# A change to a kernel

A Trainium2 kernel in raw Bass. Each change is traced through the code before it is run; then its result is given, and at the end why.

## The inputs

The reference program's inputs, by name, type and shape:

~~~text
x: float32 [16, 256, 256]
ctx_1024: float32 [16, 77, 256]
L0_xattn_sa_norm_w: float32 [256]
L0_xattn_sa_wq: float32 [256, 256]
L0_xattn_sa_wk: float32 [256, 256]
L0_xattn_sa_wv: float32 [256, 256]
L0_xattn_sa_wo: float32 [256, 256]
L0_xattn_ca_norm_w: float32 [256]
L0_xattn_ca_wq: float32 [256, 256]
L0_xattn_ca_wk: float32 [256, 256]
L0_xattn_ca_wv: float32 [256, 256]
L0_xattn_ca_wo: float32 [256, 256]
L0_xattn_mlp_norm_w: float32 [256]
L0_xattn_w_gate: float32 [256, 1024]
L0_xattn_w_up: float32 [256, 1024]
L0_xattn_w_down: float32 [1024, 256]
L1_xattn_norm1_w: float32 [256]
L1_xattn_norm1_b: float32 [256]
L1_xattn_norm2_w: float32 [256]
L1_xattn_norm2_b: float32 [256]
L1_xattn_norm3_w: float32 [256]
L1_xattn_norm3_b: float32 [256]
L1_xattn_gamma1: float32 [256]
L1_xattn_gamma2: float32 [256]
L1_xattn_fc1_w: float32 [4, 256]
L1_xattn_fc1_b: float32 [4]
L1_xattn_fc2_w: float32 [256, 4]
L1_xattn_fc2_b: float32 [256]
~~~

## The kernel

This version passes the check below. Parts that the changes do not touch are left out, as marked.

~~~python
from contextlib import ExitStack
import concourse.bass as bass
from concourse import mybir
F32 = mybir.dt.float32
F32R = mybir.dt.float32r
ALU = mybir.AluOpType
ACT = mybir.ActivationFunctionType
AX_X = mybir.AxisListType.X
P = 128
B, T, D = 16, 256, 256
SKV = 77
SKV2 = SKV + 1
NH, HD = 16, 16
INNER = 1024
FC = 4
C = D // P
QT = T // P
M = INNER // P
PAIRS = 4
# ... lines 20 to 22 left out
L1_SCALE = D ** -0.5
PARTS = ((0, 0), (0, 1), (1, 0))
# ... lines 25 to 64 stand in the diff
    def at(self, n, j):
        return n * self.per + j
def not_first(n):
    return not isinstance(n, int) or n > 0
def build(nc, x, ctx, w, vecs, norm_w, fc1t, fc1b, fc2t, fc2b, out):
    st = ExitStack()
    with st:
        def sb(name, shape, dt=F32):
            return st.enter_context(nc.sbuf_tensor(name, shape, dt))
        def sem(name):
            return st.enter_context(nc.semaphore(name))
        def sig(name, per):
            return Signal(sem(name), per)
        wt = {n: [sb(f"{n}_{p}", [P, C, D], F32R) for p in ("hi", "lo")] for n in ATTN_W}
        for n in ("gate", "up"):
            wt[n] = [sb(f"{n}_{p}", [P, C, INNER], F32R) for p in ("hi", "lo")]
        wt["down"] = [sb(f"down_{p}", [P, M, D], F32R) for p in ("hi", "lo")]
# ... lines 82 to 84 left out
        bc = sb("bc", [P, len(ROWS), D])
        fc1t_sb = sb("fc1t_sb", [P, C, FC])
# ... lines 87 to 97 stand in the diff
        h2 = sb("h2", [P, QT, D])
        ss = {t: sb(f"{t}_sumsq", [P, QT]) for t in NORM_AT}
# ... lines 100 to 103 left out
        hT_a = [sb(f"hT_a_{p}", [P, C, T], F32R) for p in ("hi", "lo")]
        hT_m = [sb(f"hT_m_{p}", [P, C, T], F32R) for p in ("hi", "lo")]
        cT = [sb(f"cT_{p}", [P, C, SKV2], F32R) for p in ("hi", "lo")]
# ... lines 107 to 127 stand in the diff
        o_sb = sb("o_sb", [P, QT, D])
        row_of = lambda k: buf[k // QT][0:1, k % QT, :]
# ... lines 130 to 135 left out
        nXT = sb("nXT", [P, C, SKV])
# ... lines 137 to 139 left out
        lsum = sb("lsum", [P, QT])
        lrec = sb("lrec", [P, QT])
# ... lines 142 to 153 stand in the diff
        s_small = sem("small_loaded")
        N_SMALL = 5 + len(ROWS) // QT
        s_whi = sem("weights_hi")
        s_wlo = sem("weights_lo")
        s_cz = sem("const_zeroed")
        s_cset = sem("const_set")
        s_vset = sem("const_vector_set")
# ... lines 161 to 166 left out
        S = {}
        for t in ("sa", "ca", "mlp"):
            for k, per in (("ss", QT), ("ms", 1), ("rstd", 1), ("xn", QT), ("T", 1), ("hi", C), ("lo", C)):
# ... lines 170 to 182 stand in the diff
                       ("sp2", QT), ("srec", 1), ("p2Tmm", 1), ("p2T", 1), ("pv2", 1), ("t1", QT), ("t2", QT),
                       ("t3", QT), ("o", QT)):
# ... lines 185 to 192 left out
            return probs[:].rearrange("p g i h t -> p (g i h t)")[:, STAGE_COL[k]:STAGE_COL[k] + cols]
        def freed(name):
# ... lines 195 to 209 stand in the diff
            return mring[M_FILLS.index(name) % 2]
        SPLIT = {t: (hT_m if t == "mlp" else hT_a) for t in NORM_AT}
# ... lines 212 to 217 left out
                eng.wait_ge(S[{"ca": "sa", "mlp": "ca"}[tag], "res"].sem, S[{"ca": "sa", "mlp": "ca"}[tag], "res"].at(n, 1))
        def norm_tile(tag):
            return mring_tile("mT") if tag == "mlp" else ring_tile((tag, "T"))[:, 0, :]
# ... lines 221 to 223 left out
            tiles = QT if tag == "sa" else 1
            return k // (2 * tiles), (k // 2) % tiles, 2 * (k % 2), k // 2
# ... lines 226 to 243 stand in the diff
            x_v = x.rearrange("b (q p) d -> b p q d", p=P)
            o_v = out.rearrange("b (q p) d -> b p q d", p=P)
            sp.dma_start(x_sb[:], x_v[0]).then_inc(x_in.sem, 16)
            sp.dma_start(normw[:].rearrange("p n c -> p (n c)"), norm_w).then_inc(s_small, 16)
# ... lines 248 to 259 left out
            def load_x(n, *_):
                if not_first(n):
                    sp.wait_ge(S["sa", "res"].sem, S["sa", "res"].at(n - 1, 1))
                sp.dma_start(x_sb[:], x_v[n]).then_inc(x_in.sem, 16)
                if not_first(n):
                    sp.wait_ge(S["cTmm"].sem, S["cTmm"].at(n - 1, 1))
                sp.dma_start(ctx_sb[:], ctx[n]).then_inc(c_in.sem, 16)
            def load_ctx_l(n):
                if not_first(n):
                    sp.wait_ge(S["nXTmm"].sem, S["nXTmm"].at(n - 1, 1))
                sp.dma_start(ctx_l[:, 0, :], ctx[n]).then_inc(cl_in.sem, 16)
# ... lines 271 to 307 stand in the diff
            def normalised(n, tag, c):
                pool.wait_ge(S[tag, "athi"].sem, S[tag, "athi"].at(n, c + 1))
# ... lines 310 to 316 stand in the diff
                nc.gpsimd.tensor_tensor(rs[tag][:], ve[tag][:], half_neg[0:r, 0:tiles], ALU.pow).then_inc(S[tag, "rs"].sem, 1)
            def lncen(n, tag):
# ... lines 319 to 325 left out
            def out_(n):
# ... lines 327 to 334 left out
                for q in range(QT):
# ... lines 336 to 342 stand in the diff
            for k, n in enumerate(W_ORDER):
                act.wait_ge(s_w[n], 16)
                nc.scalar.activation(wt[n][0][:].rearrange("p c n -> p (c n)"), stage_of(k), ACT.Copy).then_inc(s_whi, 1)
# ... lines 346 to 350 left out
            def norm(n, tag):
# ... lines 352 to 356 left out
                act.wait_ge(S[tag, "T"].sem, S[tag, "T"].at(n, 1))
# ... lines 358 to 360 left out
                                         scale=normw[:, NORM_AT[tag], c:c + 1]).then_inc(S[tag, "hi"].sem, 1)
            def ctx_transposed(n, tag):
                act.wait_ge(S["cTmm"].sem, S["cTmm"].at(n, 1))
                ps = ring_tile(("ca", "cT"))[:, 0, 0:C * SKV].rearrange("p (c t) -> p c t", c=C)
                nc.scalar.activation(cT[0][:, :, 0:SKV], ps, ACT.Copy).then_inc(S["cThi"].sem, 1)
            def qk(n, tag):
                act.wait_ge(S[tag, "qkmm"].sem, S[tag, "qkmm"].at(n, 1))
                ps = ring_tile((tag, "qk"))
                kw = T if tag == "sa" else SKV2
                nc.scalar.activation(qT[0][:], ps[:, 0, :].rearrange("p (c t) -> p c t", c=C), ACT.Copy).then_inc(S[tag, "qkhi"].sem, 1)
                nc.scalar.activation(kT[0][:, :, 0:kw], ps[:, 1, 0:C * kw].rearrange("p (c t) -> p c t", c=C), ACT.Copy).then_inc(S[tag, "qkhi"].sem, 1)
            def v(n, tag):
                act.wait_ge(S[tag, "vmm"].sem, S[tag, "vmm"].at(n, 1))
                rows_, tiles = (P, QT) if tag == "sa" else (SKV, 1)
                ps = ring_tile((tag, "v"))[0:rows_, 0, 0:tiles * D].rearrange("p (k s h d) -> p k s h d", k=tiles, h=2, d=HD)
                vv = vz[0:rows_, 0:tiles].rearrange("p k (s h) e -> p k s h e", h=2)
                for half in range(2):
                    nc.scalar.activation(vv[:, :, :, half, half * HD:(half + 1) * HD], ps[:, :, :, half, :], ACT.Copy).then_inc(S[tag, "vz"].sem, 1)
            def pack(n, tag, c):
# ... lines 380 to 385 stand in the diff
                if k % 2 == 0:
                    if g >= GRANULES:
                        act.wait_ge(S[tag, "pv"].sem, S[tag, "pv"].at(n, g - GRANULES + 1))
                    elif tag == "ca":
                        act.wait_ge(S["sa", "pv"].sem, S["sa", "pv"].at(n, 4 - GRANULES + g + 1))
                    else:
                        if not_first(n):
                            act.wait_ge(S["ca", "pv"].sem, S["ca", "pv"].at(n - 1, 2 - GRANULES + g + 1))
                rows_ = P if tag == "sa" else SKV
                nc.scalar.activation(granule(g, tag)[0:rows_, i0:i0 + 2, :, :].rearrange("p i h t -> p h i t"),
                                     ring_tile((tag, "E", k))[0:rows_].rearrange("p h (i t) -> p h i t", t=T),
                                     ACT.Exp, scale=HEAD_SCALE).then_inc(S[tag, "exp"].sem, 1)
            def normalised(n, tag, c):
                act.wait_ge(S[tag, "at"].sem, S[tag, "at"].at(n, c + 1))
                nc.scalar.activation(atT[0][:, c, :], at[:, c, :], ACT.Copy).then_inc(S[tag, "athi"].sem, 1)
            def gu(n, m):
                act.wait_ge(S["gu"].sem, S["gu"].at(n, m + 1))
                if m >= 2:
# ... lines 404 to 410 stand in the diff
                    nc.scalar.activation(dst, mring_tile(fill)[0:rows_, 0:cols], ACT.Copy).then_inc(S[done].sem, 1)
                return f
            def sc(n):
                act.wait_ge(S["lnm"].sem, S["lnm"].at(n, 1))
                for q in range(QT):
                    nc.scalar.activation(lp[:, q, :], mring_tile("sc")[:, q * SKV:(q + 1) * SKV], ACT.Exp,
                                         bias=lnm[:, q:q + 1], scale=L1_SCALE, accum_out=lsum[:, q:q + 1]).then_inc(S["lp"].sem, 1)
                nc.scalar.activation(xf[:], mring_tile("sc")[0:SKV, QT * SKV:QT * SKV + FC], ACT.Copy).then_inc(S["xf"].sem, 1)
            def h4(n):
                act.wait_ge(S["h4"].sem, S["h4"].at(n, 1))
                nc.scalar.activation(g5[0:FC, :], mring_tile("h4")[0:FC, 0:T], ACT.Gelu, bias=fc1b_sb[:, 0:1]).then_inc(S["g5"].sem, 1)
            def s2(n):
                act.wait_ge(S["snm"].sem, S["snm"].at(n, 1))
                for q in range(QT):
# ... lines 425 to 431 stand in the diff
                      "f2": evacuate("f2", "cross", "f2", flat(cross), P, QT * D),
                      "nCT": evacuate("nCTmm", "nCT", "nCT", flat(nCT), P, C * T), "s2": s2,
# ... lines 434 to 449 stand in the diff
                dve.wait_ge(s_whi, k + 1)
                hi, lo = (t[:].rearrange("p c n -> p (c n)") for t in wt[n])
                nc.vector.tensor_tensor(lo, stage_of(k), hi.bitcast(F32), ALU.subtract).then_inc(s_wlo, 1)
            def norm(n, tag):
                dve.wait_ge(S[tag, "ss"].sem, S[tag, "ss"].at(n, QT))
                nc.vector.tensor_scalar(ms[tag][:], ss[tag][:], 1.0 / D, RMS_EPS, ALU.mult, ALU.add).then_inc(S[tag, "ms"].sem, 1)
            def xn(n, tag):
# ... lines 457 to 459 left out
                    nc.vector.tensor_scalar(XN[tag][:, q, :], NORM_SRC[tag][:, q, :], rstd[tag][:, q:q + 1], None, ALU.mult).then_inc(S[tag, "xn"].sem, 1)
            def transposed(n, tag):
                dve.wait_ge(S[tag, "hi"].sem, S[tag, "hi"].at(n, C))
# ... lines 463 to 466 left out
                                                   op0=ALU.mult, op1=ALU.subtract).then_inc(S[tag, "lo"].sem, 1)
            def ctx_transposed(n, tag):
                dve.wait_ge(S["cThi"].sem, S["cThi"].at(n, 1))
                ps = ring_tile(("ca", "cT"))[:, 0, 0:C * SKV].rearrange("p (c t) -> p c t", c=C)
                nc.vector.tensor_tensor(cT[1][:, :, 0:SKV], ps, cT[0][:, :, 0:SKV].bitcast(F32), ALU.subtract).then_inc(S["cTlo"].sem, 1)
            def qk(n, tag):
                ps = ring_tile((tag, "qk"))
                kw = T if tag == "sa" else SKV2
# ... lines 475 to 477 left out
                nc.vector.tensor_tensor(kT[1][:, :, 0:kw], ps[:, 1, 0:C * kw].rearrange("p (c t) -> p c t", c=C),
                                        kT[0][:, :, 0:kw].bitcast(F32), ALU.subtract).then_inc(S[tag, "qklo"].sem, 1)
            def pack(n, tag, c):
# ... lines 481 to 491 stand in the diff
                ps = ring_tile((tag, "S", k))
                if tag == "sa":
                    nc.vector.tensor_reduce(mx[:, c, :, 2 * i:2 * i + 2].rearrange("p q h -> p h q"),
                                            ps[:].rearrange("p h (q t) -> p h q t", t=T), AX_X, ALU.max).then_inc(S[tag, "mx"].sem, 1)
# ... lines 496 to 499 left out
                                                v, AX_X, ALU.max).then_inc(S[tag, "mx"].sem, 1)
            def maxsplit(n, tag, c):
                dve.wait_ge(S[tag, "mx"].sem, S[tag, "mx"].at(n, 4 * (c + 1)))
                for at0 in (0, 64):
                    nc.vector.tensor_scalar(nm[:, c, :, at0:at0 + 8].bitcast(F32R), mx[:, c, :, :], -1.0, None, ALU.mult).then_inc(S[tag, "nm"].sem, 1)
                for k, at0 in enumerate((0, 64)):
# ... lines 506 to 514 stand in the diff
                dve.wait_ge(S[tag, "rD"].sem, S[tag, "rD"].at(n, c + 1))
                nc.vector.tensor_tensor(at[:, c, :], od[:, 0, :], rD[:], ALU.mult).then_inc(S[tag, "at"].sem, 1)
# ... lines 517 to 522 stand in the diff
                ps = mring_tile(f"gu{m}")
                dve.wait_ge(S["tanh"].sem, S["tanh"].at(n, m + 1))
                nc.vector.scalar_tensor_tensor(out=hid[:, m % 2, :], in0=hid[:, m % 2, :], scalar=1.0, in1=ps[:, 0:T], op0=ALU.add, op1=ALU.mult).then_inc(S["ga"].sem, 1)
# ... lines 526 to 533 stand in the diff
                if tag == "nx":
                    dve.wait_ge(cl_in.sem, cl_in.at(n, 16))
                else:
                    dve.wait_ge(S[{"nf": "h3", "nc": "cross"}[tag]].sem, S[{"nf": "h3", "nc": "cross"}[tag]].at(n, 1))
                src = [LN_SRC[tag][:, q, :] for q in range(tiles)]
                for q in range(tiles):
                    nc.vector.bn_stats(stats[tag][:, q, :], src[q]).then_inc(S[tag, "st"].sem, 1)
                dve.wait_ge(S[tag, "st"].sem, S[tag, "st"].at(n, tiles))
# ... lines 542 to 546 left out
            def lncen(n, tag):
# ... lines 548 to 552 left out
            def sc(n):
                dve.wait_ge(S["scmm"].sem, S["scmm"].at(n, 1))
                nc.vector.tensor_reduce(lmx[:], mring_tile("sc")[:, 0:QT * SKV].rearrange("p (q t) -> p q t", q=QT), AX_X, ALU.max).then_inc(S["lmx"].sem, 1)
# ... lines 556 to 562 left out
            def s2(n):
                dve.wait_ge(S["s2"].sem, S["s2"].at(n, 1))
                nc.vector.tensor_reduce(smx[:], mring_tile("s2")[:].rearrange("p (q t) -> p q t", q=QT), AX_X, ALU.max).then_inc(S["smx"].sem, 1)
# ... lines 566 to 569 left out
            def pv2(n):
                dve.wait_ge(S["pv2"].sem, S["pv2"].at(n, 1))
                dve.wait_ge(S["srec"].sem, S["srec"].at(n, 1))
                for q in range(QT):
                    nc.vector.scalar_tensor_tensor(out=t1[:, q, :], in0=mring_tile("pv2")[:, q * D:(q + 1) * D], scalar=srec[:, q:q + 1],
                                                   in1=bc[:, 6, :], op0=ALU.mult, op1=ALU.mult).then_inc(S["t1"].sem, 1)
# ... lines 576 to 609 stand in the diff
                for k in range(total):
                    a, b = PARTS[k // chunks]
                    last = mm(outs, left(a, k % chunks), right(b, k % chunks), start=(k == 0), stop=(k == total - 1))
                return last
            def transposed(n, tag):
                pe.wait_ge(S[tag, "xn"].sem, S[tag, "xn"].at(n, QT))
# ... lines 616 to 619 left out
                last.then_inc(S[tag, "T"].sem, 1)
            def ctx_transposed(n, tag):
# ... lines 622 to 626 left out
            def qk(n, tag):
                pe.wait_ge(S[tag, "lo"].sem, S[tag, "lo"].at(n, C))
                if tag == "ca":
                    pe.wait_ge(S["cTlo"].sem, S["cTlo"].at(n, 1))
                ps = fill(n, (tag, "qk"))
                wq, wk = wt[f"{tag}_wq"], wt[f"{tag}_wk"]
                src, kw = (hT_a, T) if tag == "sa" else (cT, SKV2)
# ... lines 634 to 647 left out
            def pack(n, tag, c):
# ... lines 649 to 660 left out
                elif c == 0:
                    ps = fill(n, (tag, "pk", 0))
                    for cc in range(C):
                        for i in range(PAIRS):
                            for part in range(2):
                                last = mm(ps[:, cc, i * SKV2:(i + 1) * SKV2], sel[:, 2 + part, i, :], kT[part][:, cc, 0:SKV2], start=(part == 0), stop=(part == 1))
                    last.then_inc(S[tag, "pkmm"].sem, 1)
            def scores(n, tag, k):
                c, i0, pairs = pair_head(k, tag)
# ... lines 670 to 704 stand in the diff
                c, kt = g // tiles, g % tiles
                pe.wait_ge(S[tag, "exp"].sem, S[tag, "exp"].at(n, 2 * (g + 1)))
# ... lines 707 to 710 left out
                        pe.wait_ge(S[tag, "at"].sem, S[tag, "at"].at(n, 1))
                    elif tag == "sa":
                        if not_first(n):
                            pe.wait_ge(S["ca", "at"].sem, S["ca", "at"].at(n - 1, 2))
                    else:
                        pe.wait_ge(S["sa", "at"].sem, S["sa", "at"].at(n, 2))
# ... lines 717 to 724 left out
                last.then_inc(S[tag, "pv"].sem, 1)
            def wo(n, tag):
# ... lines 727 to 731 left out
                last.then_inc(S[tag, "wo"].sem, 1)
            def gu(n, m):
                if m == 0:
                    pe.wait_ge(S["mlp", "lo"].sem, S["mlp", "lo"].at(n, C))
                ps = mfill(n, f"gu{m}")
# ... lines 737 to 748 stand in the diff
                    for q in range(tiles):
                        at0 = (c * tiles + q) * rows_
                        last = nc.tensor.transpose(ps[:, at0:at0 + rows_], src[:, q, c * P:(c + 1) * P], ident[0:rows_, 0:rows_])
                last.then_inc(S[signal].sem, 1)
            def t_nF(n):
                pe.wait_ge(S["nf", "nrm"].sem, S["nf", "nrm"].at(n, QT))
                transposes(n, "nFT", "nFTmm", nF, QT, P, C)
            def t_nX(n):
                pe.wait_ge(S["nx", "nrm"].sem, S["nx", "nrm"].at(n, 1))
                transposes(n, "nXT", "nXTmm", ctx_l, 1, SKV, C)
            def sc(n):
                pe.wait_ge(S["nFT"].sem, S["nFT"].at(n, 1))
                pe.wait_ge(S["nXT"].sem, S["nXT"].at(n, 1))
# ... lines 762 to 768 left out
            def pT(n):
# ... lines 770 to 774 left out
            def h4(n):
# ... lines 776 to 778 left out
                mm(ps[0:FC, 0:T], xf[:], lpT[:], start=True, stop=True).then_inc(S["h4"].sem, 1)
            def f2(n):
                pe.wait_ge(S["g5"].sem, S["g5"].at(n, 1))
# ... lines 782 to 784 left out
                last.then_inc(S["f2"].sem, 1)
# ... lines 786 to 788 left out
            def s2(n):
                pe.wait_ge(S["nCT"].sem, S["nCT"].at(n, 1))
# ... lines 791 to 794 left out
                last.then_inc(S["s2"].sem, 1)
# ... lines 796 to 798 left out
            def pv2(n):
                pe.wait_ge(S["p2T"].sem, S["p2T"].at(n, 1))
                ps = mfill(n, "pv2")
                for q in range(QT):
                    for kt in range(QT):
# ... lines 804 to 810 stand in the diff
    import concourse.bacc as bacc
# ... lines 812 to 831 left out
~~~

## The check

Each version is built for the chip and then run in the instruction-level simulator with its race detector on. The run must end, and the outputs must be finite and agree with the reference within bounds. A version can fail by a data race, a semaphore race, a deadlock, NaN or inf, wrong values, a read of memory that it has not written, or a refusal by the build. The simulator fills memory that was never written with NaN and refuses most reads of bytes that still belong to an earlier tile.

## Change 1, to the kernel above

~~~diff
--- before.py
+++ after.py
@@ -25,40 +25,44 @@
 ATTN_W = ["sa_wq", "sa_wk", "sa_wv", "sa_wo", "ca_wq", "ca_wk", "ca_wv", "ca_wo"]
 ROWS = ["n1w", "n1b", "n2w", "n2b", "n3w", "n3b", "g1", "g2"]
 PREPARE = ("norm", "xn", "T", "qk", "v", "pack")
+L1_KINDS = ("lnstat", "lncen", "out", "nFT", "sc", "pT", "h4", "f2", "nCT", "s2", "p2T", "pv2")
 ITERATION = [
-    ("norm", "mlp"), ("S", "sa", 0), ("xn", "mlp"), ("S", "sa", 1), ("T", "mlp"), ("S", "sa", 2), ("S", "sa", 3), ("maxsplit", "sa", 0),
-    ("gu", 0), ("S", "sa", 4), ("maxT", "sa", 0), ("gu", 1), ("S", "sa", 5), ("gu", 2), ("S", "sa", 6), ("gu", 3),
-    ("S", "sa", 7), ("maxsplit", "sa", 1), ("gu", 4),
-    ("E", "sa", 0), ("maxT", "sa", 1), ("gu", 5), ("E", "sa", 1), ("E", "sa", 2), ("gu", 6), ("pv", "sa", 0), ("E", "sa", 3), ("E", "sa", 4), ("gu", 7),
-    ("pv", "sa", 1), ("at", "sa", 0), ("lnstat", "nx"), ("E", "sa", 5), ("E", "sa", 6), ("pv", "sa", 2), ("lncen", "nx"), ("E", "sa", 7),
-    ("nXT",), ("pv", "sa", 3), ("at", "sa", 1), ("dn",), ("wo", "sa"),
-    ("norm", "ca"), ("lnstat", "nf"), ("cT", "ca"), ("xn", "ca"), ("T", "ca"), ("lncen", "nf"), ("qk", "ca"), ("nFT",), ("v", "ca"),
-    ("sc",), ("pack", "ca", 0), ("norm", "sa"), ("pack", "ca", 1), ("pT",), ("xn", "sa"),
-    ("S", "ca", 0), ("S", "ca", 1), ("maxsplit", "ca", 0), ("h4",), ("S", "ca", 2), ("maxT", "ca", 0), ("S", "ca", 3), ("maxsplit", "ca", 1),
-    ("f2",), ("T", "sa"), ("E", "ca", 0), ("maxT", "ca", 1), ("E", "ca", 1), ("lnstat", "nc"), ("qk", "sa"), ("E", "ca", 2), ("pv", "ca", 0), ("lncen", "nc"),
-    ("at", "ca", 0), ("E", "ca", 3), ("nCT",), ("pv", "ca", 1), ("at", "ca", 1), ("v", "sa"), ("s2",), ("pack", "sa", 0),
-    ("wo", "ca"), ("p2T",), ("pack", "sa", 1), ("pv2",), ("out",),
+    ("norm", "mlp"), ("S", "sa", 0), ("lnstat", "nf"), ("xn", "mlp"), ("S", "sa", 1), ("lncen", "nf"), ("T", "mlp"), ("S", "sa", 2), ("nFT",),
+    ("gu", 0), ("S", "sa", 3), ("maxsplit", "sa", 0), ("gu", 1), ("S", "sa", 4), ("maxT", "sa", 0), ("dnp", 0), ("S", "sa", 5), ("E", "sa", 0), ("sc",),
+    ("gu", 2), ("E", "sa", 1), ("S", "sa", 6), ("dnp", 1), ("E", "sa", 2), ("pv", "sa", 0), ("S", "sa", 7), ("maxsplit", "sa", 1), ("pT",), ("gu", 3),
+    ("E", "sa", 3), ("maxT", "sa", 1), ("dnp", 2), ("pv", "sa", 1), ("at", "sa", 0), ("h4",), ("gu", 4), ("E", "sa", 4), ("E", "sa", 5), ("dnp", 3),
+    ("f2",), ("E", "sa", 6), ("pv", "sa", 2), ("gu", 5), ("lnstat", "nc"), ("E", "sa", 7), ("dnp", 4), ("lnstat", "nx"), ("pv", "sa", 3), ("at", "sa", 1),
+    ("lncen", "nc"), ("gu", 6), ("dnp", 5), ("nCT",), ("wo", "sa"),
+    ("norm", "ca"), ("cT", "ca"), ("gu", 7), ("dnp", 6), ("s2",), ("xn", "ca"), ("T", "ca"), ("dnp", 7), ("dn",), ("p2T",), ("qk", "ca"), ("v", "ca"), ("pv2",), ("out",),
+    ("pack", "ca", 0), ("norm", "sa"), ("pack", "ca", 1), ("lncen", "nx"), ("xn", "sa"), ("S", "ca", 0), ("T", "sa"), ("S", "ca", 1), ("maxsplit", "ca", 0), ("qk", "sa"),
+    ("S", "ca", 2), ("maxT", "ca", 0), ("S", "ca", 3), ("maxsplit", "ca", 1), ("E", "ca", 0), ("nXT",), ("maxT", "ca", 1), ("E", "ca", 1),
+    ("E", "ca", 2), ("pv", "ca", 0), ("at", "ca", 0), ("E", "ca", 3), ("pv", "ca", 1), ("at", "ca", 1), ("v", "sa"), ("pack", "sa", 0), ("wo", "ca"),
+    ("pack", "sa", 1),
 ]
+LAG = 2
 def track(step):
-    if step[-1] == "mlp" or step[0] in ("gu", "dn", "lnstat", "lncen", "out", "nFT", "nXT", "sc", "pT", "h4", "f2", "nCT", "s2", "p2T", "pv2"):
+    if step[-1] in ("mlp", "nx") or step[0] in ("gu", "dnp", "dn", "nXT"):
         return -1
+    if step[0] in L1_KINDS:
+        return -LAG
     return 1 if step[0] in PREPARE and step[1] == "sa" else 0
 def fills_of(step):
     if step[0] == "T" and step[1] == "mlp":
         return [], ["mT"]
     if step[0] in ("T", "qk", "v", "wo", "cT"):
         return [(step[1], step[0])], []
-    if step[0] in ("S", "E"):
+    if step[0] in ("S", "E", "maxT"):
         return [(step[1], step[0], step[2])], []
     if step[0] == "pack":
         _, tag, c = step
         return [(tag, "pq", c)] + ([(tag, "pk", c)] if tag == "sa" or c == 0 else []), []
     if step[0] == "gu":
         return [], [f"gu{step[1]}"]
-    return [], [step[0]] if step[0] in ("dn", "nFT", "nXT", "sc", "pT", "h4", "f2", "nCT", "s2", "p2T", "pv2") else []
+    return [], [step[0]] if step[0] in ("nFT", "nXT", "sc", "pT", "h4", "f2", "nCT", "s2", "p2T", "pv2") else []
 A_FILLS = [f for step in ITERATION for f in fills_of(step)[0]]
 M_FILLS = [f for step in ITERATION for f in fills_of(step)[1]]
 A_AHEAD = [track(step) for step in ITERATION for f in fills_of(step)[0]]
+M_AHEAD = [track(step) for step in ITERATION for f in fills_of(step)[1]]
 class Signal:
     def __init__(self, sem, per):
         self.sem, self.per = sem, per
@@ -87,11 +91,10 @@
         fc1b_sb = sb("fc1b_sb", [FC, 1])
         fc2_sb = sb("fc2_sb", [FC + 1, D])
         ident = sb("ident", [P, P])
-        ones_row = sb("ones_row", [1, P])
         half_neg = sb("half_neg", [P, QT])
         ones_pad = sb("ones_pad", [P, 2, 32])
         sel = sb("sel", [P, 4, PAIRS, P], F32R)
-        maxsel = sb("maxsel", [P, 8, 2], F32R)
+        key_sel = sb("key_sel", [P, PAIRS])
         x_sb = sb("x_sb", [P, QT, D])
         ctx_sb = sb("ctx_sb", [SKV, D])
         h1 = sb("h1", [P, QT, D])
@@ -107,21 +110,22 @@
         qT = [sb(f"qT_{p}", [P, C, T], F32R) for p in ("hi", "lo")]
         kT = [sb(f"kT_{p}", [P, C, T], F32R) for p in ("hi", "lo")]
         qpk = sb("qpk", [P, 2 * PAIRS, T], F32R)
-        kpk = sb("kpk", [P, 2 * PAIRS, T], F32R)
+        kpk = sb("kpk", [P, 2, 2 * PAIRS, T], F32R)
         vz = sb("vz", [P, QT, NH, 32])
         GRANULES = 2
         probs = sb("probs", [P, GRANULES, PAIRS, 2, T])
         mx = sb("mx", [P, C, QT, 8])
         nm = sb("nm", [P, C, QT, 80])
-        negT = sb("negT", [P, C, T], F32R)
         rD = sb("rD", [P, T])
         at = xn_a
         atT = [sb(f"atT_{p}", [P, C, T], F32R) for p in ("hi", "lo")]
         hid = sb("hid", [P, 2, T])
-        hidT = [sb(f"hidT_{p}", [P, M, T], F32R) for p in ("hi", "lo")]
+        HID = 3
+        hidT = [sb(f"hidT_{p}", [P, HID, T], F32R) for p in ("hi", "lo")]
         ctx_l = sb("ctx_l", [SKV, 1, D])
         buf = [sb(f"l1_buf{i}", [P, QT, D]) for i in range(5)]
-        h3 = cross = buf[0]
+        h3 = sb("h3", [P, QT, D])
+        cross = buf[0]
         nF, nC, sp2 = buf[1], buf[2], buf[3]
         t1 = buf[3]
         nFT = nCT = p2T = buf[4]
@@ -142,12 +146,13 @@
         lpT = sb("lpT", [SKV, T])
         xf = sb("xf", [SKV, FC])
         g5 = sb("g5", [FC + 1, T])
+        ones_row = g5[0:1, 0:P]
         smx = sb("smx", [P, QT])
         snm = sb("snm", [P, QT])
         ssum = sb("ssum", [P, QT])
         srec = sb("srec", [P, QT])
         ring = [st.enter_context(nc.psum_tensor(f"ring{i}", [P, 2, 512], F32)) for i in range(2)]
-        maxT_ps = st.enter_context(nc.psum_tensor("maxT_ps", [P, 512], F32))
+        down_ps = st.enter_context(nc.psum_tensor("down_ps", [P, QT, D], F32))
         od = st.enter_context(nc.psum_tensor("od", [P, 2, T], F32))
         mring = [st.enter_context(nc.psum_tensor(f"mring{i}", [P, 512], F32)) for i in range(2)]
         s_w = {n: sem(f"w_loaded_{n}") for n in W_ORDER}
@@ -170,13 +175,13 @@
                 S[t, k] = sig(f"{t}_{k}", per)
         for t, fills in (("sa", 8), ("ca", 4)):
             for k, per in (("qkmm", 1), ("qkhi", 2), ("qklo", 2), ("vmm", 1), ("vz", 2), ("pqmm", 2), ("pkmm", 2 if t == "sa" else 1),
-                           ("pq", 2), ("pk", 2 if t == "sa" else 1), ("S", fills), ("mx", 8), ("nm", 8),
-                           ("maxT", 2), ("negT", 2), ("E", fills), ("exp", fills), ("pv", 4 if t == "sa" else 2), ("rD", 2),
+                           ("pq", 2), ("pk", 4), ("S", fills), ("mx", 8), ("nm", 8),
+                           ("maxT", 2), ("maxrows", 4), ("E", fills), ("exp", fills), ("pv", 4 if t == "sa" else 2), ("rD", 2),
                            ("at", 2), ("athi", 2), ("atlo", 2), ("wo", 1), ("res", 1)):
                 S[t, k] = sig(f"{t}_{k}", per)
         for k, per in (("cTmm", 1), ("cThi", 1), ("cTlo", 1)):
             S[k] = sig(k, per)
-        for k, per in (("gu", M), ("tanh", M), ("ga", M), ("hid", M), ("hidhi", M), ("hidlo", M), ("dn", 1), ("h3", 1),
+        for k, per in (("gu", M), ("tanh", M), ("ga", M), ("hid", M), ("hidhi", M), ("hidlo", M), ("dnp", M), ("h3", 1),
                        ("nFTmm", 1), ("nFT", 1), ("nXTmm", 1), ("nXT", 1), ("scmm", 1), ("lmx", 1), ("lnm", 1),
                        ("lp", QT), ("xf", 1), ("lrec", 1), ("lpn", QT), ("pTmm", 1), ("lpT", 1), ("h4", 1), ("g5", 1),
                        ("f2", 1), ("cross", 1), ("nCTmm", 1), ("nCT", 1), ("s2", 1), ("smx", 1), ("snm", 1),
@@ -195,15 +200,15 @@
             if isinstance(name, str):
                 if name.startswith("gu"):
                     return S["hid"], int(name[2:]) + 1
-                return {"mT": (S["mlp", "lo"], C), "dn": (S["h3"], 1), "nFT": (S["nFT"], 1), "nXT": (S["nXT"], 1),
+                return {"mT": (S["mlp", "lo"], C), "nFT": (S["nFT"], 1), "nXT": (S["nXT"], 1),
                         "sc": (S["xf"], 1), "pT": (S["lpT"], 1), "h4": (S["g5"], 1), "f2": (S["cross"], 1),
                         "nCT": (S["nCT"], 1), "s2": (S["sp2"], QT), "p2T": (S["p2T"], 1), "pv2": (S["t1"], QT)}[name]
             tag, kind, k = (*name, 0)[:3]
             return {"T": lambda: (S[tag, "lo"], C), "qk": lambda: (S[tag, "qklo"], 2), "v": lambda: (S[tag, "vz"], 2),
-                    "pq": lambda: (S[tag, "pq"], k + 1), "pk": lambda: (S[tag, "pk"], k + 1),
+                    "pq": lambda: (S[tag, "pq"], k + 1), "pk": lambda: (S[tag, "pk"], 2 * (k + 1) if tag == "sa" else 4),
                     "S": lambda: (S[tag, "mx"], (k + 1) * (1 if tag == "sa" else 2)),
                     "E": lambda: (S[tag, "exp"], k + 1), "wo": lambda: (S[tag, "res"], 1),
-                    "cT": lambda: (S["cTlo"], 1)}[kind]()
+                    "cT": lambda: (S["cTlo"], 1), "maxT": lambda: (S[tag, "maxrows"], 2 * (k + 1))}[kind]()
         def ring_tile(name):
             return ring[A_FILLS.index(name) % 2]
         def mring_tile(name):
@@ -226,18 +231,17 @@
         def granule(g, tag):
             return probs[:, g % GRANULES]
         def run(eng, todo):
-            def one(it, tracks):
+            def one(it):
                 for step in ITERATION:
-                    f = todo.get(step[0])
-                    if f and track(step) in tracks:
-                        f(it + track(step), *step[1:])
-            one(-1, (1,))
-            one(0, (0, 1))
-            one(1, (-1, 0, 1))
-            with eng.Fori(2, B - 1) as it:
-                one(it, (-1, 0, 1))
-            one(B - 1, (-1, 0))
-            one(B, (-1,))
+                    f, n = todo.get(step[0]), it + track(step)
+                    if f and (not isinstance(n, int) or 0 <= n < B):
+                        f(n, *step[1:])
+            for it in range(-1, LAG + 1):
+                one(it)
+            with eng.Fori(LAG + 1, B - 1) as it:
+                one(it)
+            for it in range(B - 1, B + LAG):
+                one(it)
         block = st.enter_context(nc.Block())
         @block.sync
         def _(sp):
@@ -271,37 +275,38 @@
             def store(n):
                 sp.wait_ge(S["o"].sem, S["o"].at(n, QT))
                 sp.dma_start(o_v[n], o_sb[:]).then_inc(stored.sem, 16)
-            load_x(1)
-            load_ctx_l(0)
-            load_x(2)
-            load_ctx_l(1)
-            store(0)
-            with sp.Fori(2, B - 1) as it:
-                load_x(it + 1)
-                load_ctx_l(it)
-                store(it - 1)
-            load_ctx_l(B - 1)
-            store(B - 2)
-            store(B - 1)
+            def iteration(it):
+                if not isinstance(it, int) or 0 <= it - 1 < B:
+                    load_ctx_l(it - 1)
+                if not isinstance(it, int) or 0 <= it < B - 1:
+                    load_x(it + 1)
+                if not isinstance(it, int) or 0 <= it - LAG < B:
+                    store(it - LAG)
+            for it in range(LAG + 1):
+                iteration(it)
+            with sp.Fori(LAG + 1, B - 1) as it:
+                iteration(it)
+            for it in range(B - 1, B + LAG):
+                iteration(it)
             sp.wait_ge(stored.sem, stored.at(B - 1, 16))
         @block.gpsimd
         def _(pool):
             nc.gpsimd.memset(ident[:], 0.0).then_inc(s_cz, 1)
             nc.gpsimd.memset(sel[:].bitcast(F32), 0.0).then_inc(s_cz, 1)
-            nc.gpsimd.memset(maxsel[:].bitcast(F32), 0.0).then_inc(s_cz, 1)
+            nc.gpsimd.memset(key_sel[:], 0.0).then_inc(s_cz, 1)
             pool.wait_ge(s_cz, 3)
             nc.gpsimd.affine_select(out=ident[:], in_=ident[:], compare_op=ALU.not_equal, fill=1.0, base=0,
                                     pattern=[[-1, P]], channel_multiplier=1).then_inc(s_cset, 1)
-            for kind, r0, step in ((0, 0, 2), (1, 1, 2), (2, 0, 1), (3, 2, 1)):
+            for kind, r0, step in ((0, 1, 2), (1, 2, 0), (2, 1, 1), (3, 3, 0)):
                 for i in range(PAIRS):
-                    v = sel[:, kind, i, :].rearrange("p (h r d) -> p h r d", h=2, r=4)[:, :, r0:r0 + step + 1:step, :]
+                    v = sel[:, kind, i, :].rearrange("p (h r d) -> p h r d", h=2, r=4)[:, :, r0:r0 + step + 1:max(step, 1), :]
                     nc.gpsimd.affine_select(out=v, in_=v.bitcast(F32), compare_op=ALU.not_equal, fill=1.0, base=-32 * i,
-                                            pattern=[[-16, 2], [0, 2], [-1, 16]], channel_multiplier=1).then_inc(s_cset, 1)
-            for part, base in enumerate((0, 8, 64, 72)):
+                                            pattern=[[-16, 2], [0, 2 if step else 1], [-1, 16]], channel_multiplier=1).then_inc(s_cset, 1)
+            for part, base in enumerate((0, 8, 64 + 1, 64 + 8 + 1)):
                 if part:
                     pool.wait_ge(s_cset, 1 + 4 * PAIRS + part)
-                nc.gpsimd.affine_select(out=maxsel[:], in_=maxsel[:].bitcast(F32), compare_op=ALU.not_equal, fill=1.0,
-                                        base=-base, pattern=[[-1, 8], [0, 2]], channel_multiplier=1).then_inc(s_cset, 1)
+                nc.gpsimd.affine_select(out=key_sel[:], in_=key_sel[:], compare_op=ALU.not_equal, fill=1.0,
+                                        base=-base, pattern=[[-2, PAIRS]], channel_multiplier=1).then_inc(s_cset, 1)
             def norm(n, tag):
                 pool.wait_ge(S[tag, "ms"].sem, S[tag, "ms"].at(n, 1))
                 nc.gpsimd.tensor_tensor(rstd[tag][:], ms[tag][:], half_neg[:], ALU.pow).then_inc(S[tag, "rstd"].sem, 1)
@@ -310,7 +315,7 @@
                 nc.gpsimd.tensor_tensor(atT[1][:, c, :], at[:, c, :], atT[0][:, c, :].bitcast(F32), ALU.subtract).then_inc(S[tag, "atlo"].sem, 1)
             def gu(n, m):
                 pool.wait_ge(S["hidhi"].sem, S["hidhi"].at(n, m + 1))
-                nc.gpsimd.tensor_tensor(hidT[1][:, m, :], hid[:, m % 2, :], hidT[0][:, m, :].bitcast(F32), ALU.subtract).then_inc(S["hidlo"].sem, 1)
+                nc.gpsimd.tensor_tensor(hidT[1][:, m % HID, :], hid[:, m % 2, :], hidT[0][:, m % HID, :].bitcast(F32), ALU.subtract).then_inc(S["hidlo"].sem, 1)
             def lnstat(n, tag):
                 r, tiles, _ = LN[tag]
                 pool.wait_ge(S[tag, "ve"].sem, S[tag, "ve"].at(n, 1))
@@ -336,7 +341,7 @@
                     pool.wait_ge(S["t3"].sem, S["t3"].at(n, q + 1))
                     nc.gpsimd.tensor_tensor(o_sb[:, q, :], t1[:, q, :], nF[:, q, :], ALU.add).then_inc(S["o"].sem, 1)
             pool.wait_ge(s_bc, 2)
-            pool.wait_ge(s_vset, 5)
+            pool.wait_ge(s_vset, 1)
             run(pool, {"norm": norm, "at": normalised, "gu": gu, "lnstat": lnstat, "lncen": lncen, "out": out_})
         @block.scalar
         def _(act):
@@ -380,6 +385,11 @@
                 act.wait_ge(S[tag, "pqmm"].sem, S[tag, "pqmm"].at(n, c + 1))
                 ps = ring_tile((tag, "pq", c))[:].rearrange("p b (s t) -> p (b s) t", t=T)
                 nc.scalar.activation(qpk[:, PAIRS * c:PAIRS * (c + 1), :], ps, ACT.Copy).then_inc(S[tag, "pq"].sem, 1)
+            def maxT(n, tag, c):
+                act.wait_ge(S[tag, "maxT"].sem, S[tag, "maxT"].at(n, c + 1))
+                for r0 in (0, 64):
+                    ps = ring_tile((tag, "maxT", c))[r0:r0 + 16, 0:1, 0:T].to_broadcast([16, PAIRS, T])
+                    nc.scalar.activation(qpk[r0:r0 + 16, PAIRS * c:PAIRS * (c + 1), :], ps, ACT.Copy).then_inc(S[tag, "maxrows"].sem, 1)
             def exps(n, tag, k):
                 act.wait_ge(S[tag, "E"].sem, S[tag, "E"].at(n, k + 1))
                 c, kt, i0, g = shifted_at(k, tag)
@@ -404,7 +414,11 @@
                     act.wait_ge(S["hidlo"].sem, S["hidlo"].at(n, m - 1))
                 nc.scalar.activation(hid[:, m % 2, :], mring_tile(f"gu{m}")[:, 0:T], ACT.Tanh, scale=0.5).then_inc(S["tanh"].sem, 1)
                 act.wait_ge(S["hid"].sem, S["hid"].at(n, m + 1))
-                nc.scalar.activation(hidT[0][:, m, :], hid[:, m % 2, :], ACT.Copy).then_inc(S["hidhi"].sem, 1)
+                if m >= HID:
+                    act.wait_ge(S["dnp"].sem, S["dnp"].at(n, m - HID + 1))
+                elif not_first(n):
+                    act.wait_ge(S["dnp"].sem, S["dnp"].at(n - 1, M))
+                nc.scalar.activation(hidT[0][:, m % HID, :], hid[:, m % 2, :], ACT.Copy).then_inc(S["hidhi"].sem, 1)
             def evacuate(signal, done, fill, dst, rows_, cols):
                 def f(n):
                     act.wait_ge(S[signal].sem, S[signal].at(n, 1))
@@ -425,7 +439,7 @@
                     nc.scalar.activation(sp2[:, q, :], mring_tile("s2")[:, q * T:(q + 1) * T], ACT.Exp,
                                          bias=snm[:, q:q + 1], scale=L1_SCALE, accum_out=ssum[:, q:q + 1]).then_inc(S["sp2"].sem, 1)
             flat = lambda t: t[:].rearrange("p c t -> p (c t)")
-            run(act, {"norm": norm, "T": transposed, "cT": ctx_transposed, "qk": qk, "v": v, "pack": pack, "E": exps, "at": normalised, "gu": gu,
+            run(act, {"norm": norm, "T": transposed, "cT": ctx_transposed, "qk": qk, "v": v, "pack": pack, "maxT": maxT, "E": exps, "at": normalised, "gu": gu,
                       "nFT": evacuate("nFTmm", "nFT", "nFT", flat(nFT), P, C * T),
                       "nXT": evacuate("nXTmm", "nXT", "nXT", flat(nXT), P, C * SKV),
                       "sc": sc, "pT": evacuate("pTmm", "lpT", "pT", lpT[:], SKV, T), "h4": h4,
@@ -434,16 +448,15 @@
                       "p2T": evacuate("p2Tmm", "p2T", "p2T", flat(p2T), P, QT * T)})
         @block.vector
         def _(dve):
-            nc.vector.memset(ones_row[:], 1.0).then_inc(s_vset, 1)
             nc.vector.memset(half_neg[:], -0.5).then_inc(s_vset, 1)
             nc.vector.memset(vz[:], 0.0).then_inc(s_vset, 1)
             nc.vector.memset(g5[:], 1.0).then_inc(s_vset, 1)
-            nc.vector.memset(negT[:].bitcast(F32), 0.0).then_inc(s_vset, 1)
+            nc.vector.memset(kpk[:].bitcast(F32), 0.0).then_inc(s_vset, 1)
             for p in range(2):
                 nc.vector.memset(cT[p][:].bitcast(F32), 0.0).then_inc(s_vset, 1)
             nc.vector.memset(ones_pad[:], 0.0).then_inc(s_vset, 1)
             nc.vector.memset(nm[:], 0.0).then_inc(s_vset, 1)
-            dve.wait_ge(s_vset, 9)
+            dve.wait_ge(s_vset, 8)
             for half in range(2):
                 nc.vector.memset(ones_pad[:, half, half * HD:(half + 1) * HD], 1.0).then_inc(s_vset, 1)
             for k, n in enumerate(W_ORDER):
@@ -481,11 +494,18 @@
                 if tag == "sa":
                     dve.wait_ge(S[tag, "pkmm"].sem, S[tag, "pkmm"].at(n, c + 1))
                     ps = ring_tile((tag, "pk", c))[:].rearrange("p b (s t) -> p (b s) t", t=T)
-                    nc.vector.tensor_copy(kpk[:, PAIRS * c:PAIRS * (c + 1), :], ps).then_inc(S[tag, "pk"].sem, 1)
+                    for half in range(2):
+                        r = slice(64 * half, 64 * half + 64)
+                        nc.vector.tensor_tensor(kpk[r, half, PAIRS * c:PAIRS * (c + 1), :], ps[r],
+                                                key_sel[r].rearrange("p (s o) -> p s o", o=1).to_broadcast([64, PAIRS, T]), ALU.add).then_inc(S[tag, "pk"].sem, 1)
                 elif c == 0:
                     dve.wait_ge(S[tag, "pkmm"].sem, S[tag, "pkmm"].at(n, 1))
-                    ps = ring_tile((tag, "pk", 0))[:, :, 0:PAIRS * SKV2].rearrange("p b (s t) -> p b s t", t=SKV2)
-                    nc.vector.tensor_copy(kpk[:, :, 0:SKV2].rearrange("p (b s) t -> p b s t", b=2), ps).then_inc(S[tag, "pk"].sem, 1)
+                    for cc in range(C):
+                        for half in range(2):
+                            r = slice(64 * half, 64 * half + 64)
+                            ps = ring_tile((tag, "pk", 0))[r, cc, 0:PAIRS * SKV2].rearrange("p (s t) -> p s t", t=SKV2)
+                            nc.vector.tensor_tensor(kpk[r, half, PAIRS * cc:PAIRS * (cc + 1), 0:SKV2], ps,
+                                                    key_sel[r].rearrange("p (s o) -> p s o", o=1).to_broadcast([64, PAIRS, SKV2]), ALU.add).then_inc(S[tag, "pk"].sem, 1)
             def maxima(n, tag, k):
                 dve.wait_ge(S[tag, "S"].sem, S[tag, "S"].at(n, k + 1))
                 c, i, pairs = pair_head(k, tag)
@@ -506,9 +526,6 @@
                     dve.wait_ge(S[tag, "nm"].sem, S[tag, "nm"].at(n, 4 * c + k + 1))
                     nc.vector.scalar_tensor_tensor(out=nm[:, c, :, at0 + 8:at0 + 16], in0=mx[:, c, :, :], scalar=-1.0, in1=nm[:, c, :, at0:at0 + 8],
                                                    op0=ALU.mult, op1=ALU.subtract).then_inc(S[tag, "nm"].sem, 1)
-            def maxT(n, tag, c):
-                dve.wait_ge(S[tag, "maxT"].sem, S[tag, "maxT"].at(n, c + 1))
-                nc.vector.tensor_copy(negT[0:80, c, :], maxT_ps[0:80, 0:T]).then_inc(S[tag, "negT"].sem, 1)
             def normalise(n, tag, c):
                 dve.wait_ge(S[tag, "pv"].sem, S[tag, "pv"].at(n, (QT if tag == "sa" else 1) * (c + 1)))
                 nc.vector.reciprocal(rD[:], od[:, 1, :]).then_inc(S[tag, "rD"].sem, 1)
@@ -517,6 +534,8 @@
             def wo(n, tag):
                 dve.wait_ge(S[tag, "wo"].sem, S[tag, "wo"].at(n, 1))
                 src, dst = (x_sb, h1) if tag == "sa" else (h1, h2)
+                if tag == "ca" and not_first(n):
+                    dve.wait_ge(S["h3"].sem, S["h3"].at(n - 1, 1))
                 ps = ring_tile((tag, "wo"))[:, 0, :].rearrange("p (q d) -> p q d", q=QT)
                 nc.vector.tensor_tensor(dst[:], src[:], ps, ALU.add).then_inc(S[tag, "res"].sem, 1)
             def gu(n, m):
@@ -526,8 +545,8 @@
                 dve.wait_ge(S["ga"].sem, S["ga"].at(n, m + 1))
                 nc.vector.scalar_tensor_tensor(out=hid[:, m % 2, :], in0=hid[:, m % 2, :], scalar=0.5, in1=ps[:, T:2 * T], op0=ALU.mult, op1=ALU.mult).then_inc(S["hid"].sem, 1)
             def dn(n):
-                dve.wait_ge(S["dn"].sem, S["dn"].at(n, 1))
-                nc.vector.tensor_tensor(h3[:], h2[:], mring_tile("dn")[:].rearrange("p (q d) -> p q d", q=QT), ALU.add).then_inc(S["h3"].sem, 1)
+                dve.wait_ge(S["dnp"].sem, S["dnp"].at(n, M))
+                nc.vector.tensor_tensor(h3[:], h2[:], down_ps[:], ALU.add).then_inc(S["h3"].sem, 1)
             LN_SRC = {"nf": h3, "nx": ctx_l, "nc": cross}
             def lnstat(n, tag):
                 r, tiles, _ = LN[tag]
@@ -576,34 +595,41 @@
             dve.wait_ge(s_small, 16 * N_SMALL)
             dve.wait_ge(s_bc, 2)
             run(dve, {"norm": norm, "xn": xn, "T": transposed, "cT": ctx_transposed, "qk": qk, "pack": pack, "S": maxima, "maxsplit": maxsplit,
-                      "maxT": maxT, "at": normalise, "wo": wo, "gu": gu, "dn": dn, "lnstat": lnstat, "lncen": lncen, "sc": sc, "s2": s2, "pv2": pv2})
+                      "at": normalise, "wo": wo, "gu": gu, "dn": dn, "lnstat": lnstat, "lncen": lncen, "sc": sc, "s2": s2, "pv2": pv2})
         @block.tensor
         def _(pe):
             mm = nc.tensor.matmul
             pe.wait_ge(s_small, 16 * N_SMALL)
-            pe.wait_ge(s_vset, 11)
+            pe.wait_ge(s_vset, 10)
             for k in range(len(ROWS)):
-                last = mm(ring[k // 4][:, (k // 2) % 2, (k % 2) * D:(k % 2 + 1) * D], ones_row[:], row_of(k), start=True, stop=True)
+                last = mm(ring[k // 4][:, (k // 2) % 2, (k % 2) * D:(k % 2 + 1) * D], ones_row, row_of(k), start=True, stop=True)
             last.then_inc(s_bcmm, 1)
             pe.wait_ge(s_bc, 2)
             pe.wait_ge(s_cset, 1 + 4 * PAIRS + 4)
             pe.wait_ge(s_wlo, len(W_ORDER))
             def exists(n):
                 return not isinstance(n, int) or 0 <= n < B
+            def last_fill(k, ahead, n):
+                it, last = n - ahead[k], k - 2
+                while last >= k - len(ahead):
+                    batch = it + ahead[last] - int(last < 0)
+                    if exists(batch):
+                        return last, batch
+                    last -= 2
+                return None
             def fill(n, name):
                 k = A_FILLS.index(name)
-                it, last = n - A_AHEAD[k], k - 2
-                while last >= k - len(A_FILLS) and not exists(it + A_AHEAD[last] - int(last < 0)):
-                    last -= 2
-                if last >= k - len(A_FILLS):
-                    signal, j = freed(A_FILLS[last])
-                    pe.wait_ge(signal.sem, signal.at(it + A_AHEAD[last] - int(last < 0), j))
+                before = last_fill(k, A_AHEAD, n)
+                if before:
+                    signal, j = freed(A_FILLS[before[0]])
+                    pe.wait_ge(signal.sem, signal.at(before[1], j))
                 return ring[k % 2]
             def mfill(n, name):
                 k = M_FILLS.index(name)
-                if k >= 2 or not_first(n):
-                    signal, j = freed(M_FILLS[k - 2])
-                    pe.wait_ge(signal.sem, signal.at(n - int(k < 2), j))
+                before = last_fill(k, M_AHEAD, n)
+                if before:
+                    signal, j = freed(M_FILLS[before[0]])
+                    pe.wait_ge(signal.sem, signal.at(before[1], j))
                 return mring[k % 2]
             def product(outs, left, right, chunks):
                 total = len(PARTS) * chunks
@@ -670,35 +696,27 @@
                 ps = fill(n, (tag, "S", k))
                 kw = T if tag == "sa" else SKV2
                 for i in range(pairs):
-                    for q in range(QT):
-                        for half in range(2):
-                            r = slice(64 * half, 64 * half + 64)
+                    for half in range(2):
+                        for q in range(QT):
                             col = (i * QT + q) * kw
-                            last = mm(ps[:, half, col:col + kw], qpk[r, PAIRS * c + i0 + i, q * P:(q + 1) * P], kpk[r, PAIRS * c + i0 + i, 0:kw], start=True, stop=True)
+                            slot = PAIRS * c + i0 + i
+                            last = mm(ps[:, half, col:col + kw], qpk[:, slot, q * P:(q + 1) * P], kpk[:, half, slot, 0:kw], start=True, stop=True)
                 last.then_inc(S[tag, "S"].sem, 1)
             def maxT(n, tag, c):
                 pe.wait_ge(S[tag, "nm"].sem, S[tag, "nm"].at(n, 4 * (c + 1)))
-                if c:
-                    pe.wait_ge(S[tag, "negT"].sem, S[tag, "negT"].at(n, 1))
-                elif tag == "sa":
-                    if not_first(n):
-                        pe.wait_ge(S["ca", "negT"].sem, S["ca", "negT"].at(n - 1, 2))
-                else:
-                    pe.wait_ge(S["sa", "negT"].sem, S["sa", "negT"].at(n, 2))
-                for q in range(QT):
-                    last = nc.tensor.transpose(maxT_ps[0:80, q * P:(q + 1) * P], nm[:, c, q, :], ident[:])
+                ps = fill(n, (tag, "maxT", c))
+                for q in range(QT):
+                    last = nc.tensor.transpose(ps[0:80, 0, q * P:(q + 1) * P], nm[:, c, q, :], ident[:])
                 last.then_inc(S[tag, "maxT"].sem, 1)
             def shifted(n, tag, k):
                 c, kt, i0, g = shifted_at(k, tag)
-                pe.wait_ge(S[tag, "negT"].sem, S[tag, "negT"].at(n, c + 1))
+                pe.wait_ge(S[tag, "maxrows"].sem, S[tag, "maxrows"].at(n, 2 * (c + 1)))
                 ps = fill(n, (tag, "E", k))
                 rows_ = P if tag == "sa" else SKV
-                for u in range(2):
-                    i = i0 + u
-                    for half in range(2):
-                        r = slice(64 * half, 64 * half + 64)
-                        mm(ps[0:rows_, half, u * T:(u + 1) * T], kpk[r, PAIRS * c + i, kt * P:kt * P + rows_], qpk[r, PAIRS * c + i, :], start=True, stop=False)
-                        last = mm(ps[0:rows_, half, u * T:(u + 1) * T], maxsel[r, 2 * i + half, 0:1].to_broadcast([64, rows_]), negT[r, c, :], start=False, stop=True)
+                for half in range(2):
+                    for u in range(2):
+                        slot = PAIRS * c + i0 + u
+                        last = mm(ps[0:rows_, half, u * T:(u + 1) * T], kpk[:, half, slot, kt * P:kt * P + rows_], qpk[:, slot, :], start=True, stop=True)
                 last.then_inc(S[tag, "E"].sem, 1)
             def pv(n, tag, g):
                 rows_, tiles = (P, QT) if tag == "sa" else (SKV, 1)
@@ -737,12 +755,15 @@
                 for k, name in enumerate(("gate", "up")):
                     last = product(ps[:, k * T:(k + 1) * T], lambda a, kc: wt[name][a][:, kc, m * P:(m + 1) * P], lambda b, kc: hT_m[b][:, kc, :], C)
                 last.then_inc(S["gu"].sem, 1)
-            def dn(n):
-                pe.wait_ge(S["hidlo"].sem, S["hidlo"].at(n, M))
-                ps = mfill(n, "dn")
-                for q in range(QT):
-                    last = product(ps[:, q * D:(q + 1) * D], lambda a, kc: hidT[a][:, kc, q * P:(q + 1) * P], lambda b, kc: wt["down"][b][:, kc, :], M)
-                last.then_inc(S["dn"].sem, 1)
+            def dnp(n, m):
+                pe.wait_ge(S["hidlo"].sem, S["hidlo"].at(n, m + 1))
+                if m == 0 and not_first(n):
+                    pe.wait_ge(S["h3"].sem, S["h3"].at(n - 1, 1))
+                for q in range(QT):
+                    for k, (a, b) in enumerate(PARTS):
+                        last = mm(down_ps[:, q, :], hidT[a][:, m % HID, q * P:(q + 1) * P], wt["down"][b][:, m, :],
+                                  start=(m == 0 and q == 0 and k == 0), stop=(m == M - 1 and k == len(PARTS) - 1), skip_group_check=True)
+                last.then_inc(S["dnp"].sem, 1)
             def transposes(n, name, signal, src, tiles, rows_, cols):
                 ps = mfill(n, name)
                 for c in range(cols):
@@ -804,7 +825,7 @@
                         last = mm(ps[:, q * D:(q + 1) * D], p2T[:, kt, q * P:(q + 1) * P], nC[:, kt, :], start=(kt == 0), stop=(kt == QT - 1))
                 last.then_inc(S["pv2"].sem, 1)
             run(pe, {"T": transposed, "cT": ctx_transposed, "qk": qk, "v": v, "pack": pack, "S": scores, "maxT": maxT, "E": shifted,
-                     "pv": pv, "wo": wo, "gu": gu, "dn": dn, "nFT": t_nF, "nXT": t_nX, "sc": sc, "pT": pT, "h4": h4, "f2": f2,
+                     "pv": pv, "wo": wo, "gu": gu, "dnp": dnp, "nFT": t_nF, "nXT": t_nX, "sc": sc, "pT": pT, "h4": h4, "f2": f2,
                      "nCT": t_nC, "s2": s2, "p2T": t_p2, "pv2": pv2})
 def kernel(**inputs):
     import numpy as np
~~~

### Trace

1. Hunks in order.
- Constants: new `ITERATION`, `LAG = 2`, `track` (mlp, nx, gu, dnp, dn, nXT at -1, L1 kinds at -2). `maxT` becomes an A fill, `dn` leaves the M fills, and `M_AHEAD` is new.
- SBUF: `ones_row` becomes a view of `g5`, `maxsel` gives way to `key_sel`, `kpk` is [P,2,8,T], `negT` goes, `hidT` has 3 slots, `h3` is its own tensor.
- PSUM: `maxT_ps` is replaced by `down_ps`.
- Signals: `pk` per 4, `maxrows` 4 for `negT`, `dnp` M for `dn`. `freed`, `run` and the SP loop are rewritten.
- Pool: `sel` rows shift, `key_sel`, `hidT` slots, `s_vset` 1.
- ACT: `maxT`, and `dnp` waits in `gu`.
- DVE: memsets, packed keys by half, no `maxT`, an h3 wait in `wo`, `dn` from `down_ps`.
- PE: `last_fill`, full 128-row score matmuls, `maxT` in the ring, `dnp`.

2. Space. PSUM is ring 2x2 banks + down_ps 1 + od 1 + mring 2 = 8 banks. SBUF: kpk +8192, h3 +2048, hidT -10240, negT -2048, ones_row -512, the rest tiny. The sum shrinks.

3. Start-up counts. DVE memsets: half_neg 1, vz 2, g5 3, kpk 4, cT 5 and 6, ones_pad 7, nm 8; DVE waits 8, and two more give PE's 10. Pool's wait of 1 is met by `half_neg`, the first. `s_cset` is 1 + 16 + 4 = 21, as PE waits. Part 1 waits 18 = ident, 16 sel, part 0. DVE reads `key_sel` only after `pkmm`, which follows PE's wait for 21. `ones_row` is read before `s_bcmm`, long before ACT's `h4` rewrites g5 rows 0-3.

4. Packing. Does the row layout still give hi·hi + lo·hi + hi·lo? Kind 0 slices 1:4:2 (q hi in r1, r3), kind 1 is r2 (q lo), kind 2 is r1, r2 (k hi), kind 3 is r3 (k lo). Products: hi·hi, lo·hi, hi·lo. Row group r0 is zero from sel. `key_sel` has ones at 2s, 8+2s, 65+2s, 73+2s; head 2i+half of `mx` lands in transposed rows 2i+half and 8+2i+half, plus 64 for the second copy. They match. In S, qpk rows 0-15 and 64-79 are still zero, so the ones add nothing; in E they add the -max hi and lo parts.

5. The other half. With 128 rows contracted, `kpk[:, 0]` rows 64-127 must be zero. The memset does that, and later writes touch only `kpk[r, half]`. No unwritten bytes enter.

6. Operands. `tensor_tensor` takes one PSUM input and `key_sel[r]` with the same start partition as the output. ACT reads 16 rows at partition 0 or 64, legal starts. `pk` on ca gives C x 2 = 4 increments, on sa 2 per chunk, matching per 4.

7. Can ACT overwrite qpk rows while S reads them? PE `maxT` c waits nm 4(c+1), which needs every mx of chunk c, hence every S of it. S sa 4 to 7 use slots 4-7, disjoint from chunk 0. `pack` rewrites qpk after `pqmm`, and PE issues that after the E steps. The Trainium skill states that matmuls start and complete in program order, so this closes.

8. `scores` has no wait on pq/pk of its own; only `fill` protects it. A fills: 8 S, 8 E, 2 maxT, wo = 19; cT, T, qk, v = 23; pq0, pk0, pq1 = 26; T, qk sa, 4 S, 2 maxT, 4 E = 38; v sa, pq0, pk0, wo ca, pq1, pk1 = 44, even. S ca 0 waits pk0 at 4, pq1's fill waited pq0, and T sa waited pq1 before S ca 2. S sa 0 (k=0) waits index 42 (pq1), whose own fill waited pk0 at 2; S sa 1 waits pk1 at 4. In it=-1, pk1 skips the missing wo ca to pq0. Ordered.

9. M fills: mT, nFT, gu0, gu1, sc, gu2, pT, gu3, h4, gu4, f2, gu5, gu6, nCT, gu7, s2, p2T, pv2, nXT = 19, odd. `mring[k % 2]` is fixed by name, but for k=0 `last` = -2 names index 17 (pv2, mring1), while mring0 was last filled by index 18 (nXT). Does anything else hold mT behind ACT's nXT evacuation? ACT does nXT, then E ca 1; PE `pv ca 0` waits `exp` 2(g+1) = 2 of that batch, so it follows E ca 1 on the strict FIFO ACT queue. PE reaches mT later. Covered.

10. The twin: nFT (k=1, mring1) waits nXT instead of pv2. Its source needs `S["nf","nrm"]`, after DVE's lnstat nf, which DVE issues after its pv2 reads of the previous iteration. At it=2, mring1 was last gu5 of batch 0; `dnp` 5 waited hidlo 6. At it=17, sc (k=4, mring0) skips gu0 and mT and waits pv2(14), but it also waits nXT(15). nCT falls to nFT, p2T to f2: right banks. The parity slip leaves no unordered pair in these trips.

11. `down_ps`. Start is set only at m=0, q=0, k=0; it clears the bank's bits on all four quadrants, so q=1's first matmul overwrites and the rest add. That is the one-bank, disjoint-column idiom the Trainium skill gives. DVE reads after dnp M; the next m=0 waits h3(n-1).

12. hidT slots: ACT at m=3 waits dnp 1, at m=7 dnp 5, at m=0 dnp(n-1, 8). dnp 0 precedes gu3, and dnp 4 precedes gu7. Pool's lo part follows hidhi. No cycle.

13. Tracks. `run`: it -1 to 2, Fori 3 to 14, then 15 to 17; inside the loop n lies in 1..15. SP at it=2: ctx_l(1), x(3), store(0); at 17 only store(15). h3 of batch it-1 is made late in iteration it and read early in it+1, and the next dn follows that read through nrm, sc and scmm. h2 is rewritten by wo ca after dn.

14. Removed DVE `maxT` wait: `nm` is rewritten by maxsplit ca after mx of ca, which follows PE's S ca, issued after maxT sa. Also, xn_a is shared with `at`: T sa precedes pv ca 0, which `at` ca 0 waits on. vz is rewritten after pv through vmm. nF: Pool's out precedes its norm sa, whose rstd DVE's xn waits on.

15. Waits in left-out lines (lncen bodies, XN buffers, ACT start) cannot be checked. `skip_group_check` cannot be checked from the printed lines either. No printed line fails. The riskiest access is mT into mring0 under the odd fill count, closed by `pe.wait_ge(S[tag, "exp"].sem, S[tag, "exp"].at(n, 2 * (g + 1)))`. A pass is forecast.

Verdict before the run: it passes the check (chance of passing: 80 in 100).

### Result

The version failed with a data race.

~~~text
RaceCondition: Single-core race (core 0)
READ(qpk) without proper synchronization with prior op WRITE(qpk) which is Activation instruction #1191, but this READ is only synchronized with Activation instructions through #1190.
Prior Instruction I-1396 : ACT Activation wait:S[ca_pqmm]>=32 out=[dt.float32r@qpk_set+1024:[[2048, 128], [1, 1024]]] in=[dt.float32@ring1_set:[[1024, 128], [1, 1024]], 0, 1, 0] func=ActivationFunctionType.Copy  update:S[ca_pq]++1
Current Instruction I-5859 :  PE Matmult wait:S[ca_mx]>=124 out=[dt.float32@ring0_set:[[1024, 128], [1, 78]]] in=[dt.float32r@kpk_set+1024:[[4096, 128], [1, 78]], dt.float32r@qpk_set+1024:[[2048, 128], [1, 128]]] start_tensor_calc=True stop_tensor_calc=True tile_size=(128, 128) tile_position=(0, 0) 
~~~

## Trying a fix

Activation #1191 is `pack` ca, chunk 1: its own wait `ca_pqmm`>=32 is 15*2+2, so batch 15. The PE reader waits `ca_mx`>=124 = 15*8+4, the fill wait of S ca 2; it reads `qpk` from slot 4. `scores` has no operand wait. Normally `("T", "sa", ...)`, index 27, waits for pq1, index 25, before S ca 2, index 30. At it=15 that T belongs to batch 16 and is skipped. S ca 0 then waits for pk0, S ca 1 and 2 for `mx`, and maxT ca 0 reaches back to pq1 only afterwards. The new `ITERATION`, which puts T and qk sa between the ca scores, set this off; step 8 missed the tail. `scores` must wait for its own operands in every trip. Its `kpk` operand leans on fills in the same way, so both waits go there.

~~~diff
--- before.py
+++ after.py
@@ -694,4 +694,6 @@
             def scores(n, tag, k):
                 c, i0, pairs = pair_head(k, tag)
+                pe.wait_ge(S[tag, "pq"].sem, S[tag, "pq"].at(n, c + 1))
+                pe.wait_ge(S[tag, "pk"].sem, S[tag, "pk"].at(n, 2 * (c + 1) if tag == "sa" else 4))
                 ps = fill(n, (tag, "S", k))
                 kw = T if tag == "sa" else SKV2
~~~

S ca 2 of batch 15 now waits for `pq` 32, the increment of #1191. The `pk` targets match 2 per sa chunk and 4 for ca. ACT and DVE issue both producers before any work that depends on these scores, so no cycle arises, and each semaphore is raised by one engine in order. No space changes. The rest of it=15 and the tail trips could hide another race; the odd M ring recounts as covered by other waits. Left-out lines keep some doubt. Chance of passing: 83 in 100.

The patched version passed the check.

The run bears out the cause and ends without the race; the patched version was not run on a chip. The patch cures the fault: the score matmuls wait for both operands in every trip. Since `fill` already covered the other trips, those waits are redundant there, and no sound overlap or part of the change goes. The `pk` wait was not tested alone. `last_fill` could also be mended: with 19 M fills, mT names pv2 on the other ring tile instead of nXT.

## Why change 1 failed

A ring-slot wait orders a tile's reuse; it orders an SBUF operand only by accident, and only where the fill that carries it runs. Before the change pq0, pk0, pq1, `S ca 0` and `S ca 1` were adjacent fills, so `S ca 1` always waited for pq1. The Trainium skill's overview says engines synchronise only through semaphores; with none ordering this pair, a chip may read stale queries.

The trace in hindsight. Step 8 went wrong. It noted that "`scores` has no wait on pq/pk of its own", then closed with "T sa waited pq1 before S ca 2". That holds only where `T sa` runs. The step allowed for missing steps at it=-1 but not at the other end.

Step 13 listed iterations 15 to 17 but did not replay the A ring there. The printed code showed the gap: `track` returns 1 for `T sa`, and `run` requires `0 <= n < B`.

Step 15's "No printed line fails" and its pick of mT as the riskiest access fall with it. The 44-fill count was right, and so were the waits for pk0 and for the sa fills. The patched version showed no second fault.

To carry over. When a reordered schedule leaves a data dependency to a ring-slot wait, check that in every iteration where the dependent read runs, prologue and epilogue included, a fill whose wait covers it, or another such wait, comes before the read. Look hardest where that fill belongs to another batch track.
